# A change to a kernel

A Trainium2 kernel in raw Bass. Each change is traced through the code before it is run; then its result is given, and at the end why.

## The inputs

The reference program's inputs, by name, type and shape:

~~~text
L0_attn_x: float32 [4, 512, 128]
L0_attn_W_dq: float32 [64, 128]
L0_attn_W_uq: float32 [128, 64]
L0_attn_W_dkv: float32 [64, 128]
L0_attn_W_uk: float32 [128, 64]
L0_attn_W_uv: float32 [128, 64]
L0_attn_W_o: float32 [128, 128]
L0_ffn_router_w: float32 [128, 8]
L0_ffn_w0_kernel: float32 [8, 128, 688]
L0_ffn_w1_kernel: float32 [8, 128, 688]
L0_ffn_wo_kernel: float32 [8, 688, 128]
L1_attn_Wq: float32 [128, 128]
L1_attn_Wk: float32 [128, 128]
L1_attn_Wv: float32 [128, 128]
L1_attn_Wo: float32 [128, 128]
L1_attn_bo: float32 [128]
L1_ffn_Wr1: float32 [128, 32]
L1_ffn_br1: float32 [32]
L1_ffn_Wr2: float32 [32, 8]
L1_ffn_br2: float32 [8]
L1_ffn_Ws1: float32 [128, 512]
L1_ffn_bs1: float32 [512]
L1_ffn_Ws2: float32 [512, 128]
L1_ffn_bs2: float32 [128]
L1_ffn_We1: float32 [8, 128, 512]
L1_ffn_be1: float32 [8, 512]
L1_ffn_We2: float32 [8, 512, 128]
L1_ffn_be2: float32 [8, 128]
~~~

## The kernel

This version passes the check below. Parts that the changes do not touch are left out, as marked.

~~~python
from contextlib import ExitStack
import concourse.bass as bass
from concourse import mybir
F32 = mybir.dt.float32
F32R = mybir.dt.float32r
F16 = mybir.dt.float16
U32 = mybir.dt.uint32
I32 = mybir.dt.int32
BF16 = mybir.dt.bfloat16
ALU = mybir.AluOpType
ACT = mybir.ActivationFunctionType
AX = mybir.AxisListType.X
P = 128
BATCH, SEQ, C = 4, 512, 128
TOK = BATCH * SEQ
TILES = TOK // P
QT = SEQ // P
BLOCKS = TOK // 512
EPS = 1e-5
G, E = 8, 8
GTOK = TOK // G
CAP = (int(2.0 * GTOK / E) + 3) // 4 * 4
HID0 = 688
HCH = -(-HID0 // P)
HP = 8 * -(-HID0 // (8 * HCH))
HSZ = [min(HP, HID0 - HP * c) for c in range(HCH)]
SLOTS = E * CAP
# ... lines 28 to 31 left out
TURN = [2, 4]
# ... lines 33 to 35 left out
ICH = HID1 // P
E1 = E + 1
RH = C // 4
RING = 8
# ... lines 40 to 60 stand in the diff
KVL = 64
QUADS = NH // 4
UNITS = BATCH * QUADS
# ... lines 64 to 83 left out
CONST_AT = {}
# ... lines 85 to 131 left out
def program(nc, a, const, out):
    ctx = ExitStack()
    with ctx:
# ... lines 135 to 138 left out
        def over(name, under, skip, shape, dt):
            return nc.alloc_sbuf_tensor_at(name, shape, dt, offset=where[under] + skip)
# ... lines 141 to 145 left out
        def const_part(name, rows=P):
            lo, hi = CONST_AT[name]
            return K[0:rows, lo:hi]
        IDENT, IOTA = const_part("ident"), const_part("iota")
# ... lines 150 to 158 left out
        normed = sb("normed", [P, 2 * TOK])
# ... lines 160 to 171 left out
        lg, ex, raw, eq, key, m1, rest, m2, place = [te("r_" + n) for n in
# ... lines 173 to 180 left out
        at = [(2 * HID0 + HCH * C) * n for n in range(2)]
# ... lines 182 to 185 left out
        cmb = sb("cmb", [P, 4, SLOTS])
# ... lines 187 to 191 left out
        ei = sb("ei", [P, E, G, CAP])
        eo = sb("eo", [P, G, E, CAP])
# ... lines 194 to 210 left out
        ei_l = over("ei_low", "d1", 0, [P, E, G, CAP], F32R)
        u1h = over("u1_high", "aarena", 0, [P, E1, HID1], F32R)
        d1h = over("d1_high", "warena", 0, [P, E1, ICH, C], F32R)
        eo_f = eo[:, :, :, :].rearrange("p g e c -> p (g e c)")
        h1 = eo_f[0:RH + 1, 0:TOK]
# ... lines 216 to 218 left out
        hid_h = over("hid_high", "wide", 0, [P, RING, 512], F32R)
        hid_f = over("hid_full", "wide", 4 * RING * 512, [P, RING, 512], F32)
        hid_l = over("hid_low", "wide", 4 * RING * 512, [P, RING, 512], F32R)
        ei_f = ei[:, :, :, :].rearrange("p e g c -> p (e g c)")
        shared_t = cmb[:, :, :]
# ... lines 224 to 235 stand in the diff
        spare_dl = [over(f"spare_dl{n}", u, o + 6144, [P, ICH, C], F32R) for n, (u, o) in enumerate(spare_at)]
        m_b = sb("m_b", [P, TILES + 1, E], BF16)
        pos_f, a_f, b_f = [sb(n, [P, PAIRS1]) for n in ("pos_f", "a_f", "b_f")]
        pos_u, a_u, b_u = [sb(n, [P, PAIRS1], U32) for n in ("pos_u", "a_u", "b_u")]
        idx_u = sb("idx_u", [P, TABLE], U32)
        spares, spare_from, spare_to, spare_off = [sb(n, [P, E]) for n in ("spares", "spare_from", "spare_to", "spare_off")]
        pre = sb("pre", [P, E, E])
        spare_m, spare_m2 = [sb(n, [P, SPARE, E]) for n in ("spare_m", "spare_m2")]
        spare_w = sb("spare_w", [P, SPARE, ICH, E])
        spare_f = sb("spare_f", [P, SPARE])
        spare_e = sb("spare_e", [P, SPARE], I32)
        be1o = sb("be1o", [P, SPARE, ICH])
        be2o = sb("be2o", [P, SPARE])
        xn_d = nc.dram_tensor("xn_d", (TOK, C), F32).ap()
        y_d = nc.dram_tensor("y_d", ((STATIC + SPARE) * SLOTS1, C), F32).ap()
        awk, at = {}, 0
# ... lines 252 to 293 left out
        B = [pairs[n // 2][:, n % 2, :] for n in range(8)]
# ... lines 295 to 310 left out
        prep_ps, prep_sb = sem("prep_ps"), sem("prep_sb")
        ln = sems("ln", "var std xn xt_ps xt xl")
        split_h, split_l, d1_in = sem("split_h"), sem("split_l"), sem("d1_in")
# ... lines 314 to 320 stand in the diff
              sems("f1", F1), sems("at1", MX)]
        PH.append(dict(PH[3]))
        for half, s in enumerate(PH):
            s["half"] = half
            s["split"] = {3: 0, 5: 1}.get(half)
            s["pass"] = {0: 0, 2: 1}.get(half)
# ... lines 327 to 340 stand in the diff
            k4 = kvT_t[:, slot, 0, :, :].unsqueeze(1).to_broadcast([P, n, HD, NH])
            return prod[:, slot % 2, :].rearrange("p (q d k) -> p q d k", q=NH, d=HD)[:, q0:q1, :, :], q4, k4
        def expert_weights(n):
# ... lines 344 to 346 left out
            if which == "up":
# ... lines 348 to 356 left out
        def _(sp):
            sp.dma_start(IDENT, const[:, 0:P]).then_inc(ident_in, 16)
# ... lines 359 to 369 left out
            sp.dma_start(be1_rows[0:E * ICH, :], a[f1 + "be1"].rearrange("e (c p) -> (e c) p", p=P)).then_inc(aw_in, 16)
            sp.dma_start(be1_rows[E * ICH:E1 * ICH, :], a[f1 + "bs1"].rearrange("(c p) -> c p", p=P)).then_inc(aw_in, 16)
# ... lines 372 to 386 left out
            def experts(s):
# ... lines 388 to 390 left out
                with sp.Fori(0, E // 2 - 1) as i:
                    for n in range(2):
                        sp.wait_ge(s["up"], HCH * (2 * i + n + 1))
                        load_up(n, 2 * i + n + 2)
                        sp.wait_ge(s["down"], 2 * i + n + 1)
# ... lines 396 to 412 left out
            def mixture1(s):
# ... lines 414 to 417 left out
                def spare_weights(i):
                    r = i % SPARE_RING
                    e = sp.value_load(spare_e[0:1, i:i + 1], min_val=0, max_val=E - 1)
                    for dst, src in ((spare_uh, u1h), (spare_ul, u1l)):
                        sp.dma_start(dst[r][:, :].bitcast(F32), src[:, bass.ds(e, 1), :].rearrange("p e h -> p (e h)").bitcast(F32))\
                          .then_inc(s[f"sw{r}"], 16)
                    for dst, src in ((spare_dh, d1h), (spare_dl, d1l)):
                        sp.dma_start(dst[r][:, :, :].rearrange("p c o -> p (c o)").bitcast(F32),
                                     src[:, bass.ds(e, 1), :, :].rearrange("p e c o -> p (e c o)").bitcast(F32))\
                          .then_inc(s[f"sw{r}"], 16)
                def y_rows(v):
                    sp.wait_ge(s["taken"], n1(s, "taken", BLOCKS + v + 1))
                    rows = slice(SLOTS1 * TILE_ORDER[v], SLOTS1 * (TILE_ORDER[v] + 1))
                    sp.dma_start(y_d[rows, :].rearrange("(s p) c -> p s c", p=P), y_t[:, v % 2, :, :])\
                      .then_inc(s[f"y_out{v % 2}"], 16)
                sp.wait_ge(s["spare"], n1(s, "spare", 1))
                sp.wait_ge(s["xn_out"], n1(s, "xn_out", 16 * BLOCKS))
                sp.wait_ge(ln["xt_ps"], BLOCKS * (s["half"] + 1))
# ... lines 436 to 441 stand in the diff
                    done = spare_of(BLOCKS + v)
                    if done is not None and done + SPARE_RING < SPARE:
                        sp.wait_ge(s["down"], n1(s, "down", BLOCKS + v + 1))
                        spare_weights(done + SPARE_RING)
# ... lines 446 to 450 left out
            sp.wait_ge(PH[0]["down"], E)
            experts(PH[2])
            sp.wait_ge(PH[2]["up"], HCH * E)
# ... lines 454 to 465 left out
        def _(pool):
# ... lines 467 to 472 left out
            def token_low(s):
                for q in range(BLOCKS):
                    pool.wait_ge(mx0["xh"], BLOCKS * s["pass"] + q + 1)
# ... lines 476 to 479 left out
            def first_low(s):
                pool.wait_ge(mx0["gates"], s["pass"] + 1)
                pool.wait_ge(mx0["wh"], SPLITS0 * (E * s["pass"] + 1))
                pool.tensor_tensor(w_l[0][:, :, :], w_f[0], w_h[:, :, :].bitcast(F32), ALU.subtract).then_inc(mx0["wl"], SPLITS0)
            def low_parts(s):
                def pair(i, last=False):
                    for n in range(2):
                        e = E * s["pass"] + 2 * i + n
                        for k, (rows, c) in enumerate(((HP, slice(0, HCH - 1)), (HSZ[-1], slice(HCH - 1, HCH)))):
                            pool.wait_ge(mx0["oh"], 2 * e + k + 1)
                            pool.tensor_tensor(wo_l[n][0:rows, c, :], wo_s[n][0:rows, c, :], wo_h[0:rows, n, c, :].bitcast(F32),
                                               ALU.subtract).then_inc(mx0["ol"], 1)
                        if n == 0 and s["pass"] == 1:
                            pool.tensor_tensor(u1l[:, bass.ds(i, 1), :], u1[:, bass.ds(i, 1), :],
                                               u1h[:, bass.ds(i, 1), :].bitcast(F32), ALU.subtract).then_inc(split_l, 1)
                        if not (last and n == 1):
                            gate(4 * i + 2 * n + 2, 1 - n)
                            for k, hc in enumerate(SPLIT_AT.values()):
                                pool.wait_ge(mx0["wh"], SPLITS0 * (e + 1) + k + 1)
                                pool.tensor_tensor(w_l[1 - n][:, :, hc], w_f[1 - n][:, :, hc], w_h[:, :, hc].bitcast(F32),
                                                   ALU.subtract).then_inc(mx0["wl"], 1)
                def gate(t, half):
                    rows = wide_r[:, bass.ds(t, 2), :].bitcast(F32).rearrange("p t (e c) -> p t e c", e=E)
                    dst = cmb[:, 2 * half:2 * half + 2, :].rearrange("p t (e c) -> p t e c", e=E)
                    pool.tensor_tensor(dst, rows, rest[:, bass.ds(t, 2), :].unsqueeze(3).to_broadcast([P, 2, E, CAP]), ALU.mult)\
                        .then_inc(mx0["cmb"], 1)
# ... lines 506 to 559 left out
            def bias_row(s):
                pool.wait_ge(ln["xt"], BLOCKS * s["half"] + 1)
                pool.memset(h1[RH:RH + 1, :], 1.0).then_inc(s["ones_row"], 1)
            def split_weights():
                for n in range(EARLY, SPLITS):
                    full, hi, lo = expert_weights(n)
# ... lines 566 to 569 left out
                    pool.tensor_tensor(lo, full, hi.bitcast(F32), ALU.subtract).then_inc(split_l, 1)
                pool.wait_ge(split_l, SPLITS)
            def mixture1(s):
                bias_row(s)
                for k in range(POOL_UNITS * ICH):
                    pool.wait_ge(s["silu"], n1(s, "silu", k + 1))
                    pool.tensor_tensor(hid_l[:, k % RING, :], hid_f[:, k % RING, :],
                                       hid_h[:, k % RING, :].bitcast(F32), ALU.subtract).then_inc(s["rest_s"], 1)
# ... lines 578 to 590 stand in the diff
                    if g >= 4:
                        pool.wait_ge(s["got"], n1(s, "got", g - 3))
                    for n in range(4):
                        col = TILES * (n % 2) + 2 * g + n // 2
                        pool.indirect_dma_start(yk[:, g % 4, n, :], None, y_d[:, :],
                                                bass.IndirectOffsetOnAxis(ap=pos_u[:, col:col + 1], axis=0))\
# ... lines 597 to 609 left out
        def _(act):
# ... lines 611 to 616 left out
            def norm(s):
                for q in range(4):
                    act.wait_ge(ln["xt_ps"], BLOCKS * s["half"] + q + 1)
                    dst = XT if s["split"] is None else XTH
                    act.activation(dst[:, 512 * q:512 * q + 512], B[q % 2], ACT.Copy).then_inc(ln["xt"], 1)
            def high_weights(first, last):
                for n in range(first, last):
                    full, hi, _ = expert_weights(n)
                    if n == FIRST_DOWN:
                        act.wait_ge(d1_in, 16 * E1)
                    act.activation(hi, full, ACT.Copy).then_inc(split_h, 1)
            def take(k):
                dst, rows, cols = prepared[k]
                act.wait_ge(prep_ps, k + 1)
                src = B[k % 2][0:rows, 0:cols]
                if k in repeated:
                    src = src.rearrange("p (h d) -> p h d", h=NH).unsqueeze(2).to_broadcast([P, NH, 3, HD])
                act.activation(dst, src, ACT.Copy).then_inc(prep_sb, 1)
            def mixture0(s, first):
                norm(s)
                for q in range(BLOCKS):
                    act.wait_ge(ln["xn"], TILES * s["half"] + 4 * q + 4)
                    act.activation(XNH[:, 4 * q:4 * q + 4, :], XN[:, 4 * q:4 * q + 4, :], ACT.Copy).then_inc(mx0["xh"], 1)
# ... lines 640 to 648 left out
                act.activation(w_h[:, :, :], w_f[0], ACT.Copy).then_inc(mx0["wh"], SPLITS0)
# ... lines 650 to 657 left out
                act.sem_inc(s["eo"], 2)
                def outputs(i, n):
                    act.wait_ge(s["down"], 2 * i + n + 1)
                    act.activation(eo[:, :, bass.ds(2 * i + n, 1), :].rearrange("p g e c -> p g (e c)"),
                                   B[DOWN0[n]].rearrange("p (g c) -> p g c", g=G), ACT.Copy).then_inc(s["eo"], 1)
                def high(c, i, n, first, last):
                    if c < 2:
# ... lines 665 to 667 left out
                        act.activation(wo_h[0:rows, n, cc, :], wo_s[n][0:rows, cc, :], ACT.Copy).then_inc(mx0["oh"], 1)
                    elif c == 2 and not (first and n == 0):
                        outputs(i if n else i - 1, 1 - n)
                    elif c in SPLIT_AT and not (last and n == 1):
# ... lines 672 to 674 left out
                        act.activation(w_h[:, :, hc], w_f[1 - n][:, :, hc], ACT.Copy).then_inc(mx0["wh"], 1)
                def pair(i, first=False, last=False):
                    for n in range(2):
                        for c in range(HCH):
                            m = HSZ[c]
                            k = 2 * HCH * i + HCH * n + c
                            ring = (HCH * n + c) % RING0
                            act.wait_ge(s["up"], k + 1)
                            act.activation(hid0_f[0:m, ring, :], B[c % 2][0:m, :], ACT.Gelu_apprx_tanh).then_inc(s["gelu"], 1)
                            high(c, i, n, first, last)
                            act.wait_ge(s["hid"], k + 3)
                            act.activation(hid0_h[0:m, ring, :], hid0_f[0:m, ring, :], ACT.Copy).then_inc(mx0["hh"], 1)
# ... lines 687 to 700 left out
            def mixture1(s):
                norm(s)
                for q in range(BLOCKS):
                    act.wait_ge(s["h1_ps"], n1(s, "h1_ps", q + 1))
                    act.activation(h1[0:RH, 512 * q:512 * q + 512], B[4 + q % 2][0:RH, :], ACT.Relu,
                                   bias=br1c[:, 0:1]).then_inc(s["h1"], 1)
                act.wait_ge(s["shifted"], n1(s, "shifted", 1))
                act.activation(gates_p, lg[:, :, :], ACT.Exp).then_inc(s["ex"], 1)
                def bias(w, c):
                    i = spare_of(w)
                    return be1c[:, static_of(w), c:c + 1] if i is None else be1o[:, i, c:c + 1]
                def hidden(w, c):
                    k = ICH * w + c
                    ring = k % RING
# ... lines 715 to 732 stand in the diff
                    if w > 0:
                        shared(w - 1)
                    if w == 1:
                        act.wait_ge(s["dlt"], n1(s, "dlt", 1))
                        act.activation(e2t[:, :], e2t[:, :], ACT.Tanh, scale=0.25).then_inc(s["tanh"], 1)
                shared(BLOCKS - 1)
                inputs(BLOCKS)
# ... lines 740 to 747 stand in the diff
            def attention(s):
                norm(s)
                def hi(n, k):
# ... lines 751 to 753 left out
                    act.activation(qk_hi[:, k, :], B[projected(n)], ACT.Identity, bias=(K_ONE if k else 0.0)).then_inc(s["a_hi"], 1)
# ... lines 755 to 759 left out
                def step(u, j, base, do):
                    n = base
                    for x in range(8):
# ... lines 763 to 770 left out
                        if x == 1 and "o" in do:
                            act.wait_ge(s["pv"], u)
                            act.activation(osb, B[7], ACT.Copy).then_inc(s["os"], 1)
# ... lines 774 to 792 left out
                act.activation(osb, B[7], ACT.Copy).then_inc(s["os"], 1)
                norm_std(TILES - QT, TILES)
            def mixing(s):
# ... lines 796 to 808 left out
                def turned(b):
                    act.wait_ge(s["ot_ps"], b + 1)
                    act.activation(o_T[:, :], B[6], ACT.Copy).then_inc(s["ot"], 1)
# ... lines 812 to 840 left out
        def _(dve):
# ... lines 842 to 853 left out
            parts = 0
# ... lines 855 to 870 left out
            def norm(s):
                for q in range(BLOCKS):
                    dve.wait_ge(ln["xt"], BLOCKS * s["half"] + q + 1)
                    cols = slice(512 * q, 512 * q + 512)
                    dve.tensor_tensor(XTL[:, cols], B[q % 2], XTH[:, cols].bitcast(F32), ALU.subtract)\
                       .then_inc(ln["xl"], 1)
            def softmax(s, lps, ex, raw, ready=1):
                dve.wait_ge(s["logits"], ready)
                ch.step(dve.tensor_reduce(top[:, :], lps, AX, ALU.max))
                dve.tensor_tensor(lg[:, :, :], lps, bc(top[:, :]), ALU.subtract).then_inc(s["shifted"], 1)
# ... lines 881 to 894 left out
            def mixture0(s, first):
# ... lines 896 to 918 left out
                dve.tensor_tensor(place_p, place[:, :, :], key[:, :, :], ALU.add).then_inc(mx0["gates"], 1)
                dve.wait_ge(mx0["gates"], s["pass"] + 1)
                def gate_table():
                    ch.step(dve.tensor_tensor(m1[:, :, :], m1[:, :, :], bc(gate1[:, :]), ALU.mult))
                    ch.step(dve.tensor_tensor(m2[:, :, :], m2[:, :, :], bc(gate2[:, :]), ALU.mult))
                    dve.tensor_tensor(rest[:, :, :], m1[:, :, :], m2[:, :, :], ALU.add).then_inc(mx0["gt"], 1)
# ... lines 925 to 930 left out
                with dve.Fori(0, E // 2) as i:
                    for n in range(2):
                        for c in range(HCH):
                            m = HSZ[c]
                            k = 2 * HCH * i + HCH * n + c
                            ring = (HCH * n + c) % RING0
# ... lines 937 to 940 left out
                            dve.tensor_tensor(hid0_l[0:m, ring, :], hid0_f[0:m, ring, :], hid0_h[0:m, ring, :].bitcast(F32),
                                              ALU.subtract).then_inc(mx0["rest"], 1)
                            if c in TURN:
                                at = 4 * i + 2 * n + TURN.index(c)
                                dve.wait_ge(s["ct_ps"], at + 1)
                                dve.tensor_copy(wide[:, bass.ds(at, 1), :].rearrange("p t s -> p (t s)"), B[5 + TURN.index(c)])\
                                   .then_inc(s["ct"], 1)
                for q in range(BLOCKS):
                    add_half(s, q, B[OUT0[q]])
                    if q > 0:
                        norm_apply(4 * q - 4, 4 * q, parts)
                    norm_stats(4 * q, 4 * q + 4)
                norm_apply(TILES - 4, TILES, parts)
            def add_half(s, q, ps):
                dve.wait_ge(s["out"], q + 1)
                xq = X[:, 4 * q:4 * q + 4, :].rearrange("p t c -> p (t c)")
                ins = dve.scalar_tensor_tensor(xq, ps, 0.5, xq, ALU.mult, ALU.add)
# ... lines 958 to 960 left out
                const_part(n) for n in "cols token e_slots spare_slots e_id spare_id".split()]
            BELOW = const_part("below").rearrange("p (e f) -> p e f", f=E)
            def places1(s):
# ... lines 964 to 970 stand in the diff
                ch.step(dve.scalar_tensor_tensor(spare_off[:, :], spare_from[:, :], float(SLOTS1), SPARE_SLOTS, ALU.mult, ALU.add))
                ch.step(dve.scalar_tensor_tensor(place[:, :, :], ranks[:, 0:TILES, :], float(SLOTS1), bce(spare_off[:, :]),
                                                 ALU.is_ge, ALU.mult))
                ch.step(dve.tensor_tensor(slot, ranks[:, 0:TILES, :], place[:, :, :], ALU.add))
                ch.step(dve.tensor_tensor(slot, slot, bce(E_SLOTS), ALU.add))
                for m, at in ((m1, m1_p), (m2, m2_p)):
                    ins = dve.tensor_tensor(at, slot, m[:, :, :], ALU.mult)
                ch.step(ins)
                ch.step(dve.tensor_reduce(pos_f[:, :], m12_p, AX, ALU.add))
# ... lines 980 to 996 left out
                dve.tensor_copy(idx_u[:, :], table).then_inc(s["idx"], 1)
            def spares1(s):
# ... lines 999 to 1013 left out
                dve.tensor_reduce(be2o[:, :], spare_m[:, :, :], AX, ALU.add).then_inc(s["spare"], 1)
            def mixture1(s):
                norm(s)
                softmax(s, logits1, gates_p, gates_p, s["pass1"] + 1)
                first_max(gates_p, gate1, m1[:, :, :], key_p, key_p)
                ch.step(dve.scalar_tensor_tensor(gates_p, m1[:, :, :], -2.0, gates_p, ALU.mult, ALU.add))
                first_max(gates_p, gate2, m2[:, :, :], key_p, key_p)
                dve.tensor_tensor(m_b[:, 0:TILES, :], m1[:, :, :], m2[:, :, :], ALU.add).then_inc(s["m"], 1)
                dve.tensor_tensor(e2t[:, :], gate1[:, :], gate2[:, :], ALU.subtract).then_inc(s["dlt"], 1)
                places1(s)
                spares1(s)
                def low(w, c):
                    k = ICH * w + c
                    ring = k % RING
# ... lines 1028 to 1039 stand in the diff
                def expert_out(w):
                    dve.wait_ge(s["down"], n1(s, "down", w + 1))
                    if w - BLOCKS >= 2:
# ... lines 1043 to 1049 stand in the diff
                        xq = X[:, 4 * w:4 * w + 4, :].rearrange("p t c -> p (t c)")
                        dve.scalar_tensor_tensor(xq, B[5], 0.5, xq, ALU.mult, ALU.add).then_inc(s["taken"], 1)
                        return
# ... lines 1053 to 1088 stand in the diff
                more = s["half"] + 1 < len(PH)
                for q in range(BLOCKS):
                    for g in (2 * q, 2 * q + 1):
                        dve.wait_ge(s[f"yg{g % 4}"], n1(s, f"yg{g % 4}", 64 * (g // 4 + 1)))
                        for k, w in enumerate((w1t, w2t)):
                            for n in range(2):
                                t = 2 * g + n
                                ins = dve.scalar_tensor_tensor(X[:, t, :], yk[:, g % 4, 2 * n + k, :], w[:, t:t + 1], X[:, t, :],
                                                               ALU.mult, ALU.add)
                            if k == 0:
                                ch.step(ins)
                        ins.then_inc(s["got"], 1)
                    dve.wait_ge(s["got"], n1(s, "got", 2 * q + 2))
# ... lines 1102 to 1108 left out
            def attention(s):
# ... lines 1110 to 1115 left out
                def max_lo(n, u, j):
                    dve.wait_ge(s["nm_hi"], u + 1)
                    dve.scalar_tensor_tensor(nm[:, 1, :], B[6][0:4, :], -1.0, nm[:, 0, :].bitcast(F32),
                                             ALU.mult, ALU.subtract).then_inc(s["nm"], 1)
                    dve.wait_ge(s["nm"], u + 1)
                    dve.sem_inc(s["a_free"], 1)
                def maxima(u, j, g):
                    r, blocks = MAXIMA[g]
                    dve.wait_ge(s["mx_ps"], NMAX * u + g + 1)
                    at = 0
# ... lines 1126 to 1137 left out
                def heads_add(n, u, b, j):
# ... lines 1139 to 1142 left out
                    dve.tensor_tensor(xs, xs, o4, ALU.add).then_inc(s["heads"], 1)
# ... lines 1144 to 1263 left out
        def _(pe):
# ... lines 1265 to 1298 left out
            def parts(out, wh, wl, xh, xl, start=True, stop=True):
                pe.matmul(out, wh, xh, start=start, stop=False)
                pe.matmul(out, wh, xl, start=False, stop=False)
                return pe.matmul(out, wl, xh, start=False, stop=stop)
            def mixture0(s, first):
# ... lines 1304 to 1343 left out
                def down(i, n, c):
                    if c == 0:
                        pe.wait_ge(s["eo"], 2 * i + n + 1)
                    if c in (0, HCH - 1):
                        pe.wait_ge(mx0["ol"], 2 * (E * s["pass"] + 2 * i + n) + 1 + (c > 0))
                    pe.wait_ge(mx0["rest"], HCH * (E * s["pass"] + 2 * i + n) + c + 1)
                    m = HSZ[c]
                    ring = (HCH * n + c) % RING0
                    ins = parts(B[DOWN0[n]], wo_h[0:m, n, c, :], wo_l[n][0:m, c, :], hid0_h[0:m, ring, :], hid0_l[0:m, ring, :],
                                start=(c == 0), stop=(c == HCH - 1))
                    if c == HCH - 1:
                        ins.then_inc(s["down"], 1)
                def pair(i, first=False):
                    for n in range(2):
                        xin = [v[:, bass.ds(2 * i + n, 1), :, :].rearrange("p e g c -> p (e g c)") for v in (ei_h, ei_l)]
                        for c in range(HCH):
# ... lines 1360 to 1362 left out
                            if c % 2 == 0:
                                pe.wait_ge(mx0["wl"], SPLITS0 * (E * s["pass"] + 2 * i + n) + c // 2 + 1)
                            for k in range(2):
                                ins = parts(B[2 * k + c % 2][0:m, :], w_h[:, k, hc], w_l[n][:, k, hc], *xin)
                            ins.then_inc(s["up"], 1)
# ... lines 1368 to 1371 left out
                            if c in TURN:
                                k = TURN.index(c)
                                pe.wait_ge(mx0["cmb"], G * s["pass"] + 2 * i + n + 1)
# ... lines 1375 to 1383 left out
                pe.wait_ge(s["eo"], E + 2)
# ... lines 1385 to 1405 left out
            def mixture1(s):
                norm(s)
                pe.wait_ge(split_l, EARLY + 1)
                for q in range(BLOCKS):
                    pe.wait_ge(ln["xt"], BLOCKS * s["half"] + q + 1)
                    pe.wait_ge(ln["xl"], BLOCKS * s["split"] + q + 1)
# ... lines 1412 to 1414 left out
                    parts(B[4 + q % 2][0:RH, :], wr1_h[:, :], wr1_l[:, :], XTH[:, cols], XTL[:, cols]).then_inc(s["h1_ps"], 1)
# ... lines 1416 to 1419 left out
                ins.then_inc(s["logits"], 1)
                def inputs(w, c):
                    if w < BLOCKS:
                        cols = slice(512 * w, 512 * w + 512)
                        return XTH[:, cols], XTL[:, cols]
# ... lines 1425 to 1431 stand in the diff
                        pe.wait_ge(s["silu"], n1(s, "silu", k - ICH + 1))
                    x2 = inputs(w, c)
                    h = slice(P * c, P * c + P)
                    i = spare_of(w)
                    if i is None:
                        e = static_of(w)
                        wh, wl = u1h[:, e, h], u1l[:, e, h]
                    else:
                        r = i % SPARE_RING
# ... lines 1441 to 1447 stand in the diff
                    if c == 0 and w >= 2:
                        if w - 2 < BLOCKS:
                            pe.wait_ge(s["sh"], n1(s, "sh", w - 1))
                        else:
                            pe.wait_ge(s["ys"], n1(s, "ys", w - 1 - BLOCKS))
                    if w < POOL_UNITS:
                        pe.wait_ge(s["rest_s"], n1(s, "rest_s", k + 1))
                    else:
                        pe.wait_ge(s["rest"], n1(s, "rest", k - ICH * POOL_UNITS + 1))
                    if spare_of(w) is None:
                        e = static_of(w)
                        wh, wl = d1h[:, e, c, :], d1l[:, e, c, :]
# ... lines 1460 to 1466 stand in the diff
                    if w < BLOCKS:
                        pe.wait_ge(s["sh"], n1(s, "sh", w + 1))
                        src = shared_t[:, w, :]
                    else:
                        pe.wait_ge(s["ys"], n1(s, "ys", w - BLOCKS + 1))
# ... lines 1472 to 1489 stand in the diff
                    up(0, c)
                for c in range(ICH):
                    up(1, c)
                    down(0, c)
# ... lines 1494 to 1500 left out
                for w in range(1, BLOCKS):
                    for c in range(ICH):
                        if w + 1 < BLOCKS:
                            up(w + 1, c)
                        down(w, c)
# ... lines 1506 to 1511 left out
                for w in range(BLOCKS):
                    turn(w)
                pe.wait_ge(split_l, SPLITS)
# ... lines 1515 to 1530 stand in the diff
                for _ in range(n):
                    pe.matmul(B[7], ident_b[:, :], ident_b[:, :].unsqueeze(1).to_broadcast([P, 4, P]), start=True, stop=True)
            def attention(s):
                norm(s)
                pe.wait_ge(prep_sb, len(gives))
                pe.wait_ge(ln["xt"], BLOCKS * (s["half"] + 1))
                def project(n, b, j, k):
# ... lines 1538 to 1540 left out
                    pe.matmul(B[projected(n)], w, XT[:, bass.ds(SEQ * b, SEQ)], start=True, stop=True).then_inc(s["a_full"], 1)
# ... lines 1542 to 1553 left out
                def rows_mask(u, g):
# ... lines 1555 to 1557 left out
                    at = P * blocks[0]
# ... lines 1559 to 1561 left out
                def rows_scores(j, g):
# ... lines 1563 to 1565 left out
                    at = 0
# ... lines 1567 to 1721 left out
~~~

## The check

Each version is built for the chip and then run in the instruction-level simulator with its race detector on. The run must end, and the outputs must be finite and agree with the reference within bounds. A version can fail by a data race, a semaphore race, a deadlock, NaN or inf, wrong values, a read of memory that it has not written, or a refusal by the build. The simulator fills memory that was never written with NaN and refuses most reads of bytes that still belong to an earlier tile. The race detector takes semaphore waits and drains, with what follows from them, as order. Queue order serves between TensorE's matmuls and transposes, except in the row-tile case below; on another engine it does not order a compute instruction's write after an earlier compute instruction's read, whatever the distance. It also counts as data races, when nothing orders them, two engines on one PSUM bank and 32-partition quadrant, reads included; two matmuls from different row tiles of one tiling mode into one bank and quadrant; and two Pool instructions in which different Q7 cores both read or both write the same 16 partitions, the cores being counted from each operand's start partition. A wait on an engine's compute instruction covers its earlier compute instructions. Most reads of SBUF or PSUM bytes last written under another tensor's name are refused, padding included.

## Change 1, to the kernel above

~~~diff
--- before.py
+++ after.py
@@ -40,21 +40,25 @@
 POOL_HEADS = 4
 TOP = 2
 STATIC = E
-SPARE = E - 1
-SLOTS1 = 512
+SLOTS1 = 256
+SPARE = TOP * TOK // SLOTS1 - 1
+ROWS1 = SLOTS1 // P
+X_RING = 4
 TABLE = (STATIC + SPARE) * SLOTS1 // P
 UNITS1 = BLOCKS + STATIC + SPARE
-TILE_ORDER = [n // 2 + STATIC * (n % 2) for n in range(STATIC + SPARE)]
+TILE_ORDER = [0, 1] + [v for n in range(6) for v in (STATIC + 2 * n, STATIC + 2 * n + 1, 2 + n)] + list(range(STATIC + 12, STATIC + SPARE))
 FIRST_SPARE = BLOCKS + TILE_ORDER.index(STATIC)
 def spare_of(w):
     v = TILE_ORDER[w - BLOCKS] if w >= BLOCKS else 0
     return v - STATIC if v >= STATIC else None
 def static_of(w):
     return E if w < BLOCKS else TILE_ORDER[w - BLOCKS]
+def width(w):
+    return 512 if w < BLOCKS else SLOTS1
 PAIRS1 = TOP * TILES
 POOL_UNITS = BLOCKS
 OH_CHUNK = 8
-SPARE_RING = 3
+SPARE_RING = 4
 GROUPS1 = 8
 NH = 16
 HD = C // NH
@@ -224,12 +228,12 @@
         yk = over("y_rows", "cmb", 0, [P, 4, 4, C], F32)
         oh_b = over("slot_in", "ei", 0, [P, PAIRS1, P], F16)
         oh_a = over("slot_block", "ei", 8192, [P, PAIRS1, TABLE], F16)
-        y_t = over("y_turned", "ei", 0, [P, 2, 4, C], F32)
-        x_t = over("x_rows", "ei", 12288, [P, 3, 4, C], F32)
-        xh = over("x_high", "ei", 18432, [P, 2, 512], F32R)
-        xl = over("x_low", "ei", 22528, [P, 2, 512], F32R)
-        y_s = over("y_cols", "ei", 26624, [P, 2, 512], F32)
-        spare_at = [("normed", 0), ("normed", 4 * TOK), ("cmb", 0)]
+        y_t = over("y_turned", "ei", 0, [P, 2, ROWS1, C], F32)
+        x_t = over("x_rows", "ei", 12288, [P, X_RING, ROWS1, C], F32)
+        xh = over("x_high", "ei", 18432, [P, 3, SLOTS1], F32R)
+        xl = over("x_low", "ei", 21504, [P, 3, SLOTS1], F32R)
+        y_s = over("y_cols", "ei", 4096, [P, 2, SLOTS1], F32)
+        spare_at = [("normed", 0), ("normed", 4 * TOK), ("cmb", 0), ("eo", 8192)]
         spare_uh = [over(f"spare_uh{n}", u, o, [P, HID1], F32R) for n, (u, o) in enumerate(spare_at)]
         spare_ul = [over(f"spare_ul{n}", u, o + 2048, [P, HID1], F32R) for n, (u, o) in enumerate(spare_at)]
         spare_dh = [over(f"spare_dh{n}", u, o + 4096, [P, ICH, C], F32R) for n, (u, o) in enumerate(spare_at)]
@@ -314,7 +318,7 @@
         mx0 = sems("mx0", "xh xlo w_in0 w_in1 wo_in0 wo_in1 wh wl oh ol m1 p1 m1c p2 gates gt cmb ei el hh rest")
         F0 = ("logits shifted ex disp disp_ps up gelu hid down eo eot_ps eot ct_ps ct out x")
         F1 = ("xn_out ones_row h1_ps h1 logits shifted ex m ranked oh table idx spare dlt tanh up silu hi rest_s rest down "
-              "sh xg0 xg1 xg2 xt xh xl ys turned taken y_out0 y_out1 sw0 sw1 sw2 yg0 yg1 yg2 yg3 got x")
+              "sh xg0 xg1 xg2 xg3 xt xh xl ys turned taken y_out0 y_out1 sw0 sw1 sw2 sw3 yg0 yg1 yg2 yg3 got x")
         AT = ("v_ps v va a_full a_hi a_free mx_ps mx nm_hi nm nm_dma st exp pv os heads")
         MX = "qkv_ps qkv prod made sc_ps sub ex pv_free pv o o_out rows ot_ps ot out_ps x"
         PH = [sems("f0a", F0), sems("at0", AT), sems("f0b", F0),
@@ -327,14 +331,22 @@
             s["pass1"] = {3: 0, 5: 1}.get(half)
         PER1 = dict(xn_out=64, ones_row=1, h1_ps=4, h1=4, logits=1, shifted=1, ex=1, m=1, ranked=1, oh=PAIRS1 // OH_CHUNK, table=1, idx=1,
                     spare=1, dlt=1, tanh=1, up=ICH * UNITS1, silu=ICH * UNITS1, hi=UNITS1 - POOL_UNITS, rest_s=ICH * POOL_UNITS,
-                    rest=ICH * (UNITS1 - POOL_UNITS), down=UNITS1, sh=BLOCKS, xg0=320, xg1=320, xg2=320, xt=15, xh=15, xl=15,
-                    ys=15, turned=UNITS1, taken=UNITS1, y_out0=128, y_out1=112, sw0=192, sw1=128, sw2=128,
+                    rest=ICH * (UNITS1 - POOL_UNITS), down=UNITS1, sh=BLOCKS, xt=STATIC + SPARE, xh=STATIC + SPARE, xl=STATIC + SPARE,
+                    ys=STATIC + SPARE, turned=UNITS1, taken=UNITS1,
+                    y_out0=16 * -(-(STATIC + SPARE) // 2), y_out1=16 * ((STATIC + SPARE) // 2),
                     yg0=128, yg1=128, yg2=128, yg3=128, got=GROUPS1, x=BLOCKS)
+        for r in range(X_RING):
+            PER1[f"xg{r}"] = 16 * ROWS1 * len(range(r, STATIC + SPARE, X_RING))
+        for r in range(SPARE_RING):
+            PER1[f"sw{r}"] = 64 * len(range(r, SPARE, SPARE_RING))
         def n1(s, name, n):
             return n + s["pass1"] * PER1[name]
         def projected(n):
             return 2 + n if isinstance(n, int) and n < 6 else 6
         block = ctx.enter_context(nc.Block())
+        def x_turned(w):
+            at = SLOTS1 * (w % 2)
+            return B[4][:, at:at + SLOTS1]
         def head_products(queries, slot, q0, q1):
             n = q1 - q0
             q4 = queries.rearrange("p (q d) -> p q d", q=n).unsqueeze(3).to_broadcast([P, n, HD, NH])
@@ -436,6 +448,8 @@
                 spare_weights(0)
                 sp.wait_ge(s["up"], n1(s, "up", ICH * BLOCKS))
                 spare_weights(1)
+                sp.wait_ge(s["logits"], s["pass1"] + 1)
+                spare_weights(3)
                 sp.wait_ge(s["turned"], n1(s, "turned", BLOCKS))
                 spare_weights(2)
                 for v in range(STATIC + SPARE):
@@ -578,13 +592,13 @@
                 pool.wait_ge(s["idx"], n1(s, "idx", 1))
                 pool.wait_ge(s["xn_out"], n1(s, "xn_out", 16 * BLOCKS))
                 for v in range(STATIC + SPARE):
-                    if v >= 3:
-                        pool.wait_ge(s["xt"], n1(s, "xt", v - 2))
-                    for k in range(4):
-                        pool.indirect_dma_start(x_t[:, v % 3, k, :], None, xn_d[:, :],
-                                                bass.IndirectOffsetOnAxis(ap=idx_u[:, 4 * TILE_ORDER[v] + k:4 * TILE_ORDER[v] + k + 1],
-                                                                          axis=0))\
-                            .then_inc(s[f"xg{v % 3}"], 16)
+                    if v >= X_RING:
+                        pool.wait_ge(s["xt"], n1(s, "xt", v - X_RING + 1))
+                    for k in range(ROWS1):
+                        at = ROWS1 * TILE_ORDER[v] + k
+                        pool.indirect_dma_start(x_t[:, v % X_RING, k, :], None, xn_d[:, :],
+                                                bass.IndirectOffsetOnAxis(ap=idx_u[:, at:at + 1], axis=0))\
+                            .then_inc(s[f"xg{v % X_RING}"], 16)
                 pool.wait_ge(s["y_out0"], n1(s, "y_out0", 16 * -(-(STATIC + SPARE) // 2)))
                 pool.wait_ge(s["y_out1"], n1(s, "y_out1", 16 * ((STATIC + SPARE) // 2)))
                 for g in range(GROUPS1):
@@ -715,18 +729,19 @@
                     act.wait_ge(s["up"], n1(s, "up", k + 1))
                     if w == FIRST_SPARE and c == 0:
                         act.wait_ge(s["spare"], n1(s, "spare", 1))
-                    ins = act.activation(hid_f[:, ring, :], B[c], ACT.Silu, bias=bias(w, c))
+                    n = width(w)
+                    ins = act.activation(hid_f[:, ring, 0:n], B[c][:, 0:n], ACT.Silu, bias=bias(w, c))
                     if w < POOL_UNITS or c + 1 < ICH:
-                        ins = act.activation(hid_h[:, ring, :], B[c], ACT.Silu, bias=bias(w, c))
+                        ins = act.activation(hid_h[:, ring, 0:n], B[c][:, 0:n], ACT.Silu, bias=bias(w, c))
                     ins.then_inc(s["silu"], 1)
                 def shared(i):
                     act.wait_ge(s["down"], n1(s, "down", i + 1))
                     act.activation(shared_t[:, i, :], B[6 + i % 2], ACT.Identity, bias=be2c[:, E:E1]).then_inc(s["sh"], 1)
                 def inputs(w):
                     act.wait_ge(s["xt"], n1(s, "xt", w - BLOCKS + 1))
-                    if w - BLOCKS >= 2:
-                        act.wait_ge(s["up"], n1(s, "up", ICH * (w - 1)))
-                    act.activation(xh[:, w % 2, :], B[4], ACT.Copy).then_inc(s["xh"], 1)
+                    if w - BLOCKS >= 3:
+                        act.wait_ge(s["up"], n1(s, "up", ICH * (w - 2)))
+                    act.activation(xh[:, w % 3, :], x_turned(w), ACT.Copy).then_inc(s["xh"], 1)
                 for w in range(BLOCKS):
                     for c in range(ICH):
                         hidden(w, c)
@@ -740,8 +755,10 @@
                 for w in range(BLOCKS, UNITS1):
                     for c in range(ICH):
                         hidden(w, c)
-                        if c == 1 and w + 1 < UNITS1:
-                            inputs(w + 1)
+                        if w == BLOCKS and c == 1:
+                            inputs(BLOCKS + 1)
+                        if c == (3 if w == BLOCKS else 1) and w + 2 < UNITS1:
+                            inputs(w + 2)
                 if s["half"] + 1 < len(PH):
                     for q in range(BLOCKS):
                         norm_std(4 * q, 4 * q + 4)
@@ -964,7 +981,7 @@
                 dve.wait_ge(s["ranked"], n1(s, "ranked", 1))
                 count = ranks[:, TILES, :]
                 ch.step(dve.tensor_scalar(spares[:, :], count, float(SLOTS1), None, ALU.is_gt))
-                for k in (2, 3):
+                for k in range(2, TOK // SLOTS1):
                     ch.step(dve.scalar_tensor_tensor(spares[:, :], count, float(k * SLOTS1), spares[:, :], ALU.is_gt, ALU.add))
                 ch.step(dve.tensor_tensor(pre[:, :, :], BELOW, spares[:, :].unsqueeze(1).to_broadcast([P, E, E]), ALU.mult))
                 ch.step(dve.tensor_reduce(spare_from[:, :], pre[:, :, :], AX, ALU.add))
@@ -1028,12 +1045,14 @@
                     dve.wait_ge(s["silu"], n1(s, "silu", k + 1))
                     if c == ICH - 1:
                         dve.wait_ge(s["hi"], n1(s, "hi", w - POOL_UNITS + 1))
-                    dve.tensor_tensor(hid_l[:, ring, :], hid_f[:, ring, :], hid_h[:, ring, :].bitcast(F32),
+                    n = width(w)
+                    dve.tensor_tensor(hid_l[:, ring, 0:n], hid_f[:, ring, 0:n], hid_h[:, ring, 0:n].bitcast(F32),
                                       ALU.subtract).then_inc(s["rest"], 1)
                 def high(w):
                     k = ICH * w + ICH - 1
                     dve.wait_ge(s["silu"], n1(s, "silu", k + 1))
-                    dve.tensor_copy(hid_h[:, k % RING, :], hid_f[:, k % RING, :]).then_inc(s["hi"], 1)
+                    n = width(w)
+                    dve.tensor_copy(hid_h[:, k % RING, 0:n], hid_f[:, k % RING, 0:n]).then_inc(s["hi"], 1)
                 def bias(w):
                     i = spare_of(w)
                     return be2c[:, static_of(w):static_of(w) + 1] if i is None else be2o[:, i:i + 1]
@@ -1043,7 +1062,7 @@
                         dve.wait_ge(s["turned"], n1(s, "turned", w - 1))
                     if w == FIRST_SPARE:
                         dve.wait_ge(s["spare"], n1(s, "spare", 1))
-                    dve.tensor_scalar(y_s[:, w % 2, :], B[6 + w % 2], bias(w), None, ALU.add).then_inc(s["ys"], 1)
+                    dve.tensor_scalar(y_s[:, w % 2, :], B[6 + w % 2][:, 0:SLOTS1], bias(w), None, ALU.add).then_inc(s["ys"], 1)
                 def take(w):
                     dve.wait_ge(s["turned"], n1(s, "turned", w + 1))
                     if w < BLOCKS:
@@ -1053,36 +1072,32 @@
                     v = w - BLOCKS
                     if v >= 2:
                         dve.wait_ge(s[f"y_out{v % 2}"], n1(s, f"y_out{v % 2}", 16 * (v // 2)))
-                    dve.tensor_copy(y_t[:, v % 2, :, :].rearrange("p s c -> p (s c)"), B[5]).then_inc(s["taken"], 1)
+                    dve.tensor_copy(y_t[:, v % 2, :, :].rearrange("p s c -> p (s c)"), B[5][:, 0:SLOTS1]).then_inc(s["taken"], 1)
                 def inputs(w):
                     dve.wait_ge(s["xh"], n1(s, "xh", w - BLOCKS + 1))
-                    dve.tensor_tensor(xl[:, w % 2, :], B[4], xh[:, w % 2, :].bitcast(F32), ALU.subtract).then_inc(s["xl"], 1)
-                def lows(w, after):
+                    dve.tensor_tensor(xl[:, w % 3, :], x_turned(w), xh[:, w % 3, :].bitcast(F32), ALU.subtract).then_inc(s["xl"], 1)
+                def lows(w, between):
                     for c in range(ICH):
                         if c == ICH - 1:
                             high(w)
                         low(w, c)
-                        if c == 1:
-                            after()
+                        if c == 1 and between < UNITS1:
+                            inputs(between)
                 dve.wait_ge(s["tanh"], n1(s, "tanh", 1))
                 dve.tensor_scalar(w1t[:, :], e2t[:, :], 0.25, 0.25, ALU.mult, ALU.add)
                 ch.step(dve.tensor_scalar(w2t[:, :], e2t[:, :], -0.25, 0.25, ALU.mult, ALU.add))
                 for w in range(BLOCKS):
                     take(w)
                 inputs(BLOCKS)
-                lows(BLOCKS, lambda: inputs(BLOCKS + 1))
+                lows(BLOCKS, BLOCKS + 1)
+                inputs(BLOCKS + 2)
                 for w in range(BLOCKS, UNITS1):
                     if w > BLOCKS:
                         expert_out(w - 1)
-                    def between():
-                        if w > BLOCKS:
-                            take(w - 1)
-                        if w + 2 < UNITS1:
-                            inputs(w + 2)
                     if w + 1 < UNITS1:
-                        lows(w + 1, between)
-                    else:
-                        between()
+                        lows(w + 1, w + 3)
+                    if w > BLOCKS:
+                        take(w - 1)
                 expert_out(UNITS1 - 1)
                 take(UNITS1 - 1)
                 dve.wait_ge(s["taken"], n1(s, "taken", UNITS1))
@@ -1425,7 +1440,7 @@
                     if c == 0:
                         pe.wait_ge(s["xh"], n1(s, "xh", w - BLOCKS + 1))
                         pe.wait_ge(s["xl"], n1(s, "xl", w - BLOCKS + 1))
-                    return xh[:, w % 2, :], xl[:, w % 2, :]
+                    return xh[:, w % 3, :], xl[:, w % 3, :]
                 def up(w, c):
                     k = ICH * w + c
                     if w > 0:
@@ -1441,7 +1456,7 @@
                         if c == 0:
                             pe.wait_ge(s[f"sw{r}"], n1(s, f"sw{r}", 64 * (i // SPARE_RING + 1)))
                         wh, wl = spare_uh[r][:, h], spare_ul[r][:, h]
-                    parts(B[c], wh, wl, *x2).then_inc(s["up"], 1)
+                    parts(B[c][:, 0:width(w)], wh, wl, *x2).then_inc(s["up"], 1)
                 def down(w, c):
                     k = ICH * w + c
                     ring = k % RING
@@ -1460,7 +1475,9 @@
                     else:
                         r = spare_of(w) % SPARE_RING
                         wh, wl = spare_dh[r][:, c, :], spare_dl[r][:, c, :]
-                    ins = parts(B[6 + w % 2], wh, wl, hid_h[:, ring, :], hid_l[:, ring, :], start=(c == 0), stop=(c == ICH - 1))
+                    n = width(w)
+                    ins = parts(B[6 + w % 2][:, 0:n], wh, wl, hid_h[:, ring, 0:n], hid_l[:, ring, 0:n],
+                                start=(c == 0), stop=(c == ICH - 1))
                     if c == ICH - 1:
                         ins.then_inc(s["down"], 1)
                 def turn(w):
@@ -1472,18 +1489,19 @@
                         src = y_s[:, w % 2, :]
                     if w > 0:
                         pe.wait_ge(s["taken"], n1(s, "taken", w))
-                    for k in range(4):
+                    for k in range(width(w) // P):
                         ins = pe.transpose(B[5][:, P * k:P * k + P], src[:, P * k:P * k + P], IDENT)
                     ins.then_inc(s["turned"], 1)
                 def turn_in(w):
                     v = w - BLOCKS
-                    pe.wait_ge(s[f"xg{v % 3}"], n1(s, f"xg{v % 3}", 64 * (v // 3 + 1)))
+                    r = v % X_RING
+                    pe.wait_ge(s[f"xg{r}"], n1(s, f"xg{r}", 16 * ROWS1 * (v // X_RING + 1)))
                     if v == 0:
                         pe.wait_ge(s["idx"], n1(s, "idx", 1))
-                    else:
-                        pe.wait_ge(s["xl"], n1(s, "xl", v))
-                    for k in range(4):
-                        ins = pe.transpose(B[4][:, P * k:P * k + P], x_t[:, v % 3, k, :], IDENT)
+                    elif v >= 2:
+                        pe.wait_ge(s["xl"], n1(s, "xl", v - 1))
+                    for k in range(ROWS1):
+                        ins = pe.transpose(x_turned(w)[:, P * k:P * k + P], x_t[:, r, k, :], IDENT)
                     ins.then_inc(s["xt"], 1)
                 pe.wait_ge(split_l, FIRST_DOWN + 1)
                 for c in range(ICH):
@@ -1515,16 +1533,16 @@
                 turn_in(BLOCKS)
                 for c in range(ICH):
                     up(BLOCKS, c)
-                    if c == 1:
-                        turn_in(BLOCKS + 1)
+                    if c % 2:
+                        turn_in(BLOCKS + 1 + c // 2)
                 for w in range(BLOCKS, UNITS1):
                     for c in range(ICH):
                         if w + 1 < UNITS1:
                             up(w + 1, c)
                         down(w, c)
-                        if c == 1 and w + 2 < UNITS1:
-                            turn_in(w + 2)
-                        if c == 1 and w > BLOCKS:
+                        if c == 1 and w + 3 < UNITS1:
+                            turn_in(w + 3)
+                        if c == 3 and w > BLOCKS:
                             turn(w - 1)
                 turn(UNITS1 - 1)
             def busy(n):
~~~

### Trace

1. Hunks, in order.
- Constants: `SLOTS1` 512 to 256, `SPARE` 15, `ROWS1` 2, `X_RING` 4, `SPARE_RING` 4, new `TILE_ORDER`, and `width(w)`.
- Overlays on "ei": `y_t`, `x_t`, `xh` and `xl` (three slots each), and `y_s` moved to 4096. A fourth spare weight slot is placed at "eo"+8192.
- Semaphores: `xg3` and `sw3` added, `PER1` counts recomputed.
- `x_turned(w)` selects half of PSUM bank `B[4]`.
- SP: `spare_weights(3)` after `logits`.
- Pool: gathers into a ring of 4, two per tile.
- ACT: widths in `hidden`; `inputs(w)` runs two tiles ahead and writes `xh[:, w % 3]`.
- DVE: `places1` loop to `TOK // SLOTS1`; widths; `inputs`, `take` and `lows` reordered.
- PE: widths; `turn_in` is three tiles ahead with a wait of `xl` at `v - 1`; `turn` moves to c == 3.

2. Constants. `SPARE = 2*2048//256 - 1 = 15`. `TABLE = 23*256//128 = 46`. `TILE_ORDER` is 2 + 18 + 3 = 23 entries: statics 0, 1, 2..7 and spares 8..19 then 20..22, each once. `UNITS1 = 4+8+15 = 27`. The spare loop now covers k = 2..7, thresholds 512 to 1792, so with the first one an expert's whole possible count up to 2048 is covered. The total of extra tiles is at most 15, since 4096 pairs fill at most 16 tiles' worth and any nonempty expert spends its static tile first. Consistent.

3. Overlay bytes. `y_t` is 2*2*128*4 = 2048: 0..2048. `y_s` is 2*256*4 = 2048: 4096..6144. `oh_b` is 0..8192. `oh_a` is 32*46*2 = 2944: 8192..11136. `x_t` is 4096: 12288..16384. `xh` is 3072: 18432..21504, and `xl` 21504..24576. Among the live arrays no two collide. `y_s` does alias `oh_b`; its first write is `expert_out(BLOCKS)`, after `down` of that unit, which follows the gathers that needed `idx`, built from the tables. `y_t` had the same position over `oh_b`, and the same chain orders both.

4. Fourth weight slot. With HID1 = 512 (ICH = 4, as the four banks and 2048-byte steps imply), it takes 8192 bytes from 8192 of "eo". CAP is 64, so "eo" holds 8*8*64*4 = 16384 bytes. The part `h1` occupies ends at 8192. It fits exactly. Other aliases in the lines left out are not shown, so they are left aside.

5. Weight ring. SP issues spares 0, 1, 3, 2, then `done + 4` after `down` of the unit using `done`. Each ring slot has its own semaphore. PE waits 64*(i//4+1), and a refill is issued only after the prior use, so one load per semaphore is in flight. Totals for 15 spares: 4, 4, 4, 3 loads, as `len(range(...))` gives.

6. `xh` and `xl` ring of 3. ACT `inputs(w)` waits `up` at 4*(w-2), meaning all of unit w-3, which is the previous user of slot w % 3. The read by PE is finished. DVE's `xl` write follows `xh` of the same unit, so it inherits this.

7. Does the pipeline deadlock? In iteration w PE runs `up(w+1,c)`, `down(w,c)`, then `turn_in(w+3)` at c = 1. For that `xl` must have reached unit w+1, which `up(w+1,0)` already required. DVE `lows(w+1, w+3)` needs `xh` of w+3, which ACT makes after `hidden(w+1,1)`; `up(w+1,1)` and `turn_in(w+3)` both come from iteration w, and `down(w,1)` needs only `rest` of w, already given. `take(w-1)` on DVE follows `lows(w+1)`, needing `up(w+1,3)`, which precedes `turn(w-1)` on PE. `turn(w-1)` needs `taken` of w-2, done after `lows(w)`. No cycle appears.

8. PSUM bank `B[4]`. `x_turned(w)` returns `B[4][:, at:at + SLOTS1]`, with at 0 or 256. `B[4]` is one [P, 512] slice of fp32, 2 KiB, hence one bank; both halves lie in it. The Trainium skill's PSUM page states that two engines in the same bank and quadrant at once collide even at disjoint columns, reads included. Question: can PE fill one half while ACT or DVE still reads the other?

9. First trips. `turn_in(4)` (v = 0), then `up(4,0)` waits `xh` 1 and `xl` 1. `turn_in(5)` comes after c = 1, so v = 0's readers are finished. That pair is ordered. Next, after `up(4,3)`, PE runs `turn_in(6)`, v = 2: it waits `xg2` at 32 and `xl` at v - 1 = 1. `xl` 1 is unit 4's, met long before. The readers of unit 5 are ACT `inputs(5)`, `act.activation(xh[:, w % 3, :], x_turned(w), ACT.Copy)`, and DVE `inputs(5)`, both needing only `xt` 2 and what follows.

10. Does another PE wait cover unit 5's readers? `up(4,2)` and `up(4,3)` wait `silu` at k - ICH + 1, k = 18 and 19, giving 15 and 16, all in unit 3. ACT runs `inputs(5)` after `hidden(4,1)`, which is silu 18, so that wait does not cover it. The gather for v = 2 has no `xt` wait (v < 4). In the other direction, ACT and DVE wait for `xt` 2, not for `xt` 3. So PE's transposes into `B[4]` columns 0..255 and ACT's read of columns 256..511, and DVE's likewise, are unordered.

11. Middle trip, w = 10: `turn_in(13)`, v = 9, waits `xl` 8, unit 11. Unit 12's readers: ACT `inputs(12)` after `hidden(10,1)`, DVE `inputs(12)` after `low(10,1)`. PE's last waits are `silu` for (10,1) in `up(11,1)` and `rest` for (10,1) in `down(10,1)`, each one instruction too early. Again unordered. The last trip, w = 23 with `turn_in(26)`, is the same.

12. Remaining places. `B[5]`: `turn` waits `taken` at w, so its full-bank handover is kept. `B[6 + w % 2]`: `down` waits `ys` two units back. Gather ring: slot reuse waits `xt` at v - 3, its last read. These close.

13. Weighing. Spaces, counts and waits for data hold, and each half of `B[4]` is itself protected from overwrite. The bank is not: the relaxed `xl` wait lets PE write it beside ACT and DVE reads from the first `turn_in(6)` onward. No printed line orders these, so the forecast is a data race on the PSUM bank.

Verdict before the run: it fails with a data race (chance of passing: 4 in 100).

### Result

The version failed with a data race.

~~~text
PsumBankConflict: PSUM bank conflict (core 0): Activation READ(banks2) and the earlier PE WRITE(banks2) both use PSUM bank 4, partitions 0-31, and nothing orders them: the earlier instruction is PE instruction #3253 and engine Activation is only synchronized with PE instructions through #3245.
Prior Instruction I-10465 :  PE Matmult out=[dt.float32@banks2_set+128:[[1024, 128], [1, 128]]] in=[dt.float32@consts_set:[[834, 128], [1, 128]], dt.float32@x_rows_75_set+640:[[1024, 128], [1, 128]]] start_tensor_calc=True stop_tensor_calc=True is_transpose=True tile_size=(128, 128) tile_position=(0, 0)  update:S[f1_xt]++1
Current Instruction I-3486 : ACT Activation wait:S[f1_xt]>=2 out=[dt.float32r@x_high_76_set+512:[[768, 128], [1, 256]]] in=[dt.float32@banks2_set+256:[[1024, 128], [1, 256]], 0, 1, 0] func=ActivationFunctionType.Copy  update:S[f1_xh]++1
~~~

## Trying a fix

Steps 9 and 10 found this. `x_rows_75_set+640` is slot 2, k = 1: `turn_in(6)` writing `banks2_set+128`; `xt` >= 2 and `banks2_set+256` are ACT `inputs(5)`. Waiting for `xl` at v hands over the whole bank; all eight banks are taken, so a second one is unavailable.

~~~diff
--- before.py
+++ after.py
@@ -1499,6 +1499,6 @@
                     if v == 0:
                         pe.wait_ge(s["idx"], n1(s, "idx", 1))
-                    elif v >= 2:
-                        pe.wait_ge(s["xl"], n1(s, "xl", v - 1))
+                    else:
+                        pe.wait_ge(s["xl"], n1(s, "xl", v))
                     for k in range(ROWS1):
                         ins = pe.transpose(x_turned(w)[:, P * k:P * k + P], x_t[:, r, k, :], IDENT)
~~~

Each `xl` follows the same tile's `xh`, so `xl` at v ends every earlier ACT and DVE read before PE writes. No cycle: `turn_in(w + 3)` needs `inputs(w + 2)`, whose `turn_in` and `up(w, 1)` precede it in PE order; `turn_in(6)` likewise needs only `inputs(5)`. Counts and space stay unchanged. The remaining risk is a fault hidden behind the first, perhaps in left-out aliases of "eo" or constants, so passing is likely but not sure. Chance of passing: 82 in 100.

The patched version passed the check.

The run confirms that the `xl` wait at v orders the handover of `B[4]`, and that the first fault hid no other that the check finds; the patched version was not run on a chip. The patch cures the fault. It gives up the overlap that the two halves were meant to allow: filling one while the other is read. The transposes stay three tiles ahead, and the rings and new tile order remain.

## Why change 1 failed

The deciding rule comes from the check and from the Trainium skill's PSUM page: two engines must be ordered per bank and 32-partition quadrant, even on disjoint columns. Before the change, `turn_in` waited for `xl` at v, so the whole bank was handed over each time.

A chip would be harmed if the accesses overlap: the page measures `PSUM_COLLISION` (status 1004) and wrong read data.

The trace in hindsight. The forecast was right, by the reported cause. Steps 8 to 10 decided it, and they hold. The message confirms the ACT side of that pair. The DVE read in step 10 and the later trips in step 11 were not reported, but they follow from the same waits.

Step 4 rested on an inferred HID1 of 512 and unseen aliases. Step 3 did not note that "ei", like "eo", is 16384 bytes, so `xh` and `xl` from 18432 run past it. The patched version keeps those placements and the new ring sizes, and the check accepts them. The failing run did not settle the deadlock argument of step 7; the patched version ran to its end with the later wait.

To carry over. When a PSUM bank is split by columns to run PE further ahead, check that each PE write is ordered against the other engines' accesses to any columns of that bank in the same quadrants, not only to the columns it overwrites.
